# A change to a kernel

A Trainium2 kernel in Tile for eight cores. Each change is traced through the code before it is run; then its result is given, and at the end why.

## The inputs

From the reference program:

~~~python
kernel_name = 'mk_rec_standalone_d1_rec_r8_39ea29'
_drawn_inputs = setup_float32
def setup_float32(seed: int=0):
    np.random.seed(seed)
    _w = jnp.asarray
    def _rec_inputs():
        import jax
        import jax.numpy as jnp
        _rk = jax.random.key(0)
        r_features = jax.random.uniform(jax.random.fold_in(_rk, 1), (512, 2, 5128), jnp.float32, 0.0, 1)
        r_stm = 0.00782532 + 1.00527 * jax.random.normal(jax.random.fold_in(_rk, 2), (512, 2, 1), jnp.float32)
        return (r_features, r_stm)
    r_features, r_stm = _rec_inputs()
    def _L0_rec_setup():
        import jax, jax.numpy as jnp
        import numpy as np
        B, P, NUM_FEATURES, M = (512, 2, 5128, 512)
        key = jax.random.key(0)
        ks = jax.random.split(key, 8)
        return {'features': jax.random.uniform(ks[0], (B, P, NUM_FEATURES), dtype=jnp.float32), 'stm': jax.random.normal(ks[1], (B, P, 1), dtype=jnp.float32), 'W_ft': jax.random.normal(ks[2], (M, NUM_FEATURES), dtype=jnp.float32) * 0.01, 'b_ft': jax.random.normal(ks[3], (M,), dtype=jnp.float32) * 0.01, 'W1': jax.random.normal(ks[4], (32, 2 * M), dtype=jnp.float32) * 0.05, 'b1': jax.random.normal(ks[5], (32,), dtype=jnp.float32) * 0.05, 'W2': jax.random.normal(ks[6], (1, 32), dtype=jnp.float32) * 0.1, 'b2': jax.random.normal(ks[7], (1,), dtype=jnp.float32) * 0.1}
    _L0_rec_all = _L0_rec_setup()
    _L0_rec_in = {k: v for k, v in _L0_rec_all.items() if k in ('W_ft', 'b_ft', 'W1', 'b1', 'W2', 'b2')}
    del _L0_rec_all
    return {'r_features': r_features, 'r_stm': r_stm, 'L0_rec_W_ft': _L0_rec_in['W_ft'], 'L0_rec_b_ft': _L0_rec_in['b_ft'], 'L0_rec_W1': _L0_rec_in['W1'], 'L0_rec_b1': _L0_rec_in['b1'], 'L0_rec_W2': _L0_rec_in['W2'], 'L0_rec_b2': _L0_rec_in['b2']}
def setup_float32(seed=0):
    import zlib
    import numpy as np
    out = dict(_drawn_inputs(seed))
    spreads = {}
    factors = {'L0_rec_b_ft': 2.8}
    for name, (base, spread) in spreads.items():
        noise = np.random.default_rng([zlib.crc32(name.encode()), seed]).standard_normal(out[name].shape)
        drawn = base * np.exp(spread * noise) if base else spread * noise
        out[name] = jnp.asarray(drawn.astype(out[name].dtype))
    for name, factor in factors.items():
        out[name] = (out[name] * factor).astype(out[name].dtype)
    return out
def setup_inputs():
    return {k: jnp.asarray(v).astype(jnp.bfloat16) for k, v in setup_float32(0).items()}
~~~

## The kernel

This version passes the check below.

~~~python
from concourse import bass, mybir
from concourse.libnrt import (
    PhysicalAddress,
    get_dma_mask_from_physical,
    logical_to_physical_core_id,
)
from concourse.masks import make_identity
CHIP = 8
NODE = 128
AX = ("core_a", "core_b", "hbm")
KT = 5
FS = 641
PAIRS = [("A", 4), ("B", 6), ("C", 2)]
STEP = {0: ("s", 1, 0)}
for _j, (_n, _q) in enumerate(PAIRS):
    for _s in range(2):
        STEP[1 + 2 * _j + _s] = (_n, _q, _s)
def input_shard_spec():
    return {
        "L0_rec_W_ft": (None, AX),
        "r_stm": (AX, None, None),
    }
def _mask(src, dst, n):
    free = get_dma_mask_from_physical(src, dst)
    eng = [e for e in range(16) if free >> e & 1][:n]
    return sum(1 << e for e in eng), len(eng)
def kernel(tc, ins, outs):
    nc = tc.nc
    bf = mybir.dt.bfloat16
    f32 = mybir.dt.float32
    A = mybir.AluOpType
    ET = mybir.EngineType
    COPY = mybir.ActivationFunctionType.Copy
    X, W = ins["r_features"], ins["L0_rec_W_ft"]
    Xr = X[:, :, :].rearrange("b p f -> (b p) f")
    out = outs[0]
    with (
        tc.sbuf_pool(name="s", bufs=1) as pool,
        tc.psum_pool(name="ptb", bufs=2) as ptb,
        tc.psum_pool(name="pacc", bufs=3) as pacc,
        tc.psum_pool(name="pone", bufs=1) as pone,
    ):
        wn = pool.tile([128, 4, FS], bf, name="wn")
        xn = [pool.tile([128, 640], bf, name=f"xn{s}") for s in range(3)]
        xp = {n: pool.tile([128, 8, 160], bf, name=f"xp{n}") for n in "BC"}
        xo = pool.tile([128, 4, 160], bf, name="xo")
        xos = pool.tile([128, 4, 160], bf, name="xos")
        wt = pool.tile([128, KT, 512], bf, name="wt")
        xt = {i: pool.tile([128, KT, 128], bf, name=f"xt{i}") for i in (0, 1, 2, 7)}
        xtp = {n: pool.tile([128, KT, 256], bf, name=f"xtp{n}") for n in "BC"}
        part = [pool.tile([128, 512], bf, name=f"part{s}") for s in range(7)]
        slots = ["s"] + [f"{n}{j}" for n, _ in PAIRS for j in range(2)]
        recv = {n: pool.tile([128, 512], bf, name=f"recv{n}") for n in slots}
        sums = {n: pool.tile([128, 512], bf, name=f"sum{n}") for n in ("A", "SA", "B", "SAB")}
        ident = pool.tile([128, 128], bf, name="ident")
        diag = pool.tile([128, 128], bf, name="diag")
        junk = pool.tile([128, 512], bf, name="junk")
        xln = pool.tile([128, 8], bf, name="xln")
        xls = pool.tile([128, 9], bf, name="xls")
        xl9 = pool.tile([9, 128], bf, name="xl9")
        wl9 = pool.tile([9, 512], bf, name="wl9")
        wlr = pool.tile([1, 512], bf, name="wlr")
        stm_c = pool.tile([128, 1], bf, name="stm_c")
        stm_f = pool.tile([128, 1], f32, name="stm_f")
        stm_p = pool.tile([128, 4], bf, name="stm_p")
        stm_pf = pool.tile([128, 4], f32, name="stm_pf")
        w1n = pool.tile([32, 1024], bf, name="w1n")
        w1t = pool.tile([128, 8, 32], bf, name="w1t")
        b1r = pool.tile([1, 32], bf, name="b1r")
        b2r = pool.tile([1, 1], bf, name="b2r")
        w2c = pool.tile([32, 1], bf, name="w2c")
        ones = pool.tile([1, 64], bf, name="ones")
        warm = pool.tile([1, 64], bf, name="warm")
        l1 = [pool.tile([128, 2, 128], bf, name=f"l1{h}") for h in range(2)]
        l2 = pool.tile([32, 64], bf, name="l2")
        res = pool.tile([1, 64], bf, name="res")
        gat = pool.tile([1, 8, 64], bf, name="gat")
        red = [pone.tile([128, 2, 128], f32, name=f"red{h}") for h in range(2)]
        misc = pone.tile([128, 512], f32, name="misc")
        def xor(p, s):
            return (p | s) - (p & s)
        for mb in range(4):
            nc.sync.dma_start(out=wn[:, mb, :], in_=W[128 * mb : 128 * mb + 128, :])
        pid = nc.scalar.partition_id()
        f0 = pid * FS
        nc.scalar.dma_start(out=xn[0][:], in_=Xr[bass.ds(xor(pid, 1) * 128, 128), bass.ds(f0, 640)])
        pair = xor(pid & 6, 4) * 128
        for s in range(2):
            nc.scalar.dma_start(out=xn[1 + s][:], in_=Xr[bass.ds(pair + 128 * s, 128), bass.ds(f0, 640)])
        pid2 = nc.sync.partition_id()
        g0 = pid2 * FS
        def quarter(dst, row, n, i):
            nc.sync.dma_start(
                out=dst[32 * i : 32 * i + 32],
                in_=Xr[bass.ds(row, n), bass.ds(g0 + 160 * i, 160)].rearrange("(j b) c -> b j c", b=32),
            )
        for n, q in PAIRS[1:]:
            row = xor(pid2 & 6, q) * 128
            for i in range(4):
                quarter(xp[n], row, 256, i)
        stm = ins["r_stm"]
        for i in range(4):
            quarter(xo, pid2 * 128, 128, i)
        for i in range(4):
            nc.sync.dma_start(
                out=stm_p[32 * i : 32 * i + 32, :],
                in_=stm[:, :, :].rearrange("b p o -> (b p o)").rearrange("(j b) -> b j", b=32),
            )
        nc.sync.dma_start(out=stm_c[:], in_=stm[:, :, :].rearrange("b p o -> (b p) o"))
        nc.sync.dma_start(out=xln[:], in_=Xr[bass.ds(pid2 * 128, 128), 640 : 8 * FS : FS])
        nc.sync.dma_start(out=w1n[:], in_=ins["L0_rec_W1"][:, :])
        nc.sync.dma_start(out=wl9[8:9, :], in_=ins["L0_rec_b_ft"][:].unsqueeze(0))
        nc.sync.dma_start(out=b1r[:], in_=ins["L0_rec_b1"][:].unsqueeze(0))
        nc.sync.dma_start(out=b2r[:], in_=ins["L0_rec_b2"][:].unsqueeze(0))
        nc.sync.dma_start(out=w2c[:], in_=ins["L0_rec_W2"][:, :].rearrange("o k -> k o"))
        with (
            tc.manual_schedule(engines={ET.PE, ET.DVE, ET.Activation}),
            tc.collective(
                replica_groups=[list(range(8))],
                shared_outs=[r[:] for r in recv.values()] + [gat[:], wl9[0:8, :]],
                sems=9,
            ) as cc,
        ):
            nc.vector.memset(junk[:], 0.0)
            nc.vector.memset(ones[:], 1.0)
            nc.vector.memset(gat[:], 0.0)
            make_identity(nc, ident[:])
            nc.scalar.copy(warm[:], ones[:])
            for w in (512, 512, 512, 512, 256):
                nc.tensor.matmul(misc[:, 0:w], lhsT=junk[:, 0:128], rhs=junk[:, 0:w], start=True, stop=True)
            def transposes(src):
                v = src[:, 0:640].rearrange("p (c k) -> p k c", k=KT)
                t = ptb.tile([128, KT, 128], bf, name="tb")
                for k in range(KT):
                    nc.tensor.transpose(t[:, k, :], v[:, k], ident[:])
                return t
            def dve_xpose(dst, src):
                v = src[:].rearrange("p j (a k) -> p k j a", k=KT)
                for k in range(KT):
                    nc.vector.transpose(dst[:, k, :], v[:, k])
            def lhs(i, k):
                if i in xt:
                    return xt[i][:, k, :]
                s = (i - 3) % 2
                return xtp["B" if i < 5 else "C"][:, k, 128 * s : 128 * s + 128]
            def mm(i):
                a = pacc.tile([128, 512], f32, name="acc")
                for k in range(KT):
                    nc.tensor.matmul(a[:], lhsT=lhs(i, k), rhs=wt[:, k, :], start=k == 0, stop=k == KT - 1)
                return a
            def evac(i, a):
                nc.scalar.copy(part[i][:], a[:])
            def into_red(src, dg, last=False):
                for mb in range(4):
                    nc.tensor.matmul(
                        red[mb // 2][:, mb % 2, :], lhsT=src[:, 128 * mb : 128 * mb + 128], rhs=dg,
                        start=False, stop=last, skip_group_check=True,
                    )
            sem = {n: cc.sems[k] for k, n in enumerate(slots)}
            cnt = {}
            def send(steps):
                for arm in tc.SwitchCoreId([ET.Pool], n=2 * NODE):
                    par = arm.node_id_4 & 1
                    rank = arm.logical % CHIP
                    base = arm.logical % NODE - rank
                    src = arm.pa.phys % NODE
                    for i in steps:
                        n, q, s = STEP[i]
                        if n == "s":
                            to, slot = rank ^ 1, "s"
                        else:
                            to, slot = ((rank & 6) ^ q) + s, f"{n}{rank & 1}"
                        dst = logical_to_physical_core_id(base + to, par, trn_type="TRN2")
                        pa = PhysicalAddress.from_phys(dst)
                        mask, cnt[slot] = _mask(src, dst, 8 if q & 4 else 16)
                        cc.remote_dma(
                            recv[slot][:], part[i][:], remote_sem=sem[slot],
                            pid=pa.pnc, routing_id=pa.rid, dma_engine_mask=mask,
                        )
            def arrived(names):
                for n in names:
                    cc.wait_inc(sem[n], cnt[n], acquire=[recv[n][:]])
            def add(dst, x, y):
                nc.vector.tensor_tensor(dst[:], x[:], y[:], op=A.add)
            for mb in range(4):
                t = transposes(wn[:, mb, :])
                nc.vector.tensor_copy(wt[:, :, 128 * mb : 128 * mb + 128], t[:])
            t = transposes(xn[0])
            nc.vector.tensor_copy(xt[0][:, 0:2], t[:, 0:2])
            nc.scalar.copy(xt[0][:, 2:5], t[:, 2:5])
            t = transposes(xn[1])
            nc.vector.tensor_copy(xt[1][:], t[:])
            a0 = mm(0)
            for mb in range(4):
                nc.tensor.matmul(
                    misc[0:1, 128 * mb : 128 * mb + 128],
                    lhsT=wn[:, mb, 640:641], rhs=ident[:], start=True, stop=True,
                )
            evac(0, a0)
            t = transposes(xn[2])
            nc.vector.tensor_copy(xt[2][:], t[:])
            nc.scalar.copy(wlr[:], misc[0:1, :])
            cc.remote_dma_broadcast_einops(
                wl9[0:8, :], wlr[:], remote_sem=cc.sems[8], repeat="R p f -> S (R p) f"
            )
            dve_xpose(xtp["B"], xp["B"])
            a1 = mm(1)
            evac(1, a1)
            a2 = mm(2)
            evac(2, a2)
            dve_xpose(xtp["C"], xp["C"])
            a3 = mm(3)
            nc.scalar.copy(stm_pf[:], stm_p[:])
            evac(3, a3)
            send([0, 1, 2, 3])
            for j in range(4):
                nc.scalar.activation(xos[:, j, :], xo[:, j, :], COPY, scale=stm_pf[:, j : j + 1])
            a4 = mm(4)
            evac(4, a4)
            dve_xpose(xt[7], xos)
            arrived(("s", "A0", "A1"))
            nc.scalar.copy(stm_f[:], stm_c[:])
            nc.scalar.activation(xls[:, 0:8], xln[:], COPY, scale=stm_f[:, 0:1])
            nc.scalar.copy(xls[:, 8:9], stm_c[:])
            nc.scalar.activation(diag[:], ident[:], COPY, scale=stm_f[:, 0:1])
            add(sums["A"], recv["A0"], recv["A1"])
            add(sums["SA"], sums["A"], recv["s"])
            a5 = mm(5)
            evac(5, a5)
            a6 = mm(6)
            nc.vector.tensor_copy(part[6][:, 0:256], a6[:, 0:256])
            nc.scalar.copy(part[6][:, 256:512], a6[:, 256:512])
            send([4, 5, 6])
            for mb in range(4):
                for k in range(KT):
                    nc.tensor.matmul(
                        red[mb // 2][:, mb % 2, :], lhsT=wt[:, k, 128 * mb : 128 * mb + 128], rhs=xt[7][:, k, :],
                        start=(mb % 2 == 0 and k == 0), stop=False, skip_group_check=True,
                    )
            tl = ptb.tile([9, 128], bf, name="tb")
            nc.tensor.transpose(tl[:], xls[:], ident[:])
            nc.scalar.copy(xl9[:], tl[:])
            wtp = ptb.tile([128, 8, 32], bf, name="tb")
            for c in range(8):
                nc.tensor.transpose(wtp[:, c, :], w1n[:, 128 * c : 128 * c + 128], ident[0:32, 0:32])
            nc.scalar.copy(w1t[:], wtp[:])
            cc.wait_inc(cc.sems[8], 16, acquire=[wl9[0:8, :]])
            arrived(("B0", "B1", "C0", "C1"))
            add(sums["B"], recv["B0"], recv["B1"])
            add(sums["SAB"], sums["SA"], sums["B"])
            into_red(wl9, xl9[:])
            into_red(sums["SAB"], diag[:])
            for h in range(2):
                for n in ("C0", "C1"):
                    for mb in (2 * h, 2 * h + 1):
                        nc.tensor.matmul(
                            red[h][:, mb % 2, :], lhsT=recv[n][:, 128 * mb : 128 * mb + 128], rhs=diag[:],
                            start=False, stop=n == "C1", skip_group_check=True,
                        )
                nc.vector.tensor_scalar(l1[h][:], red[h][:], 0.0, 1.0, op0=A.max, op1=A.min)
            ps2 = misc[0:32, 0:64]
            nc.tensor.matmul(ps2, lhsT=b1r[:], rhs=ones[:], start=True, stop=False)
            for mb in range(4):
                for p in range(2):
                    nc.tensor.matmul(
                        ps2, lhsT=w1t[:, 4 * p + mb, :], rhs=l1[mb // 2][:, mb % 2, p::2],
                        start=False, stop=(mb == 3 and p == 1),
                    )
            nc.vector.tensor_scalar(l2[:], ps2, 0.0, 1.0, op0=A.max, op1=A.min)
            ps3 = pacc.tile([1, 64], f32, name="acc")
            nc.tensor.matmul(ps3[:], lhsT=b2r[:], rhs=ones[:], start=True, stop=False)
            nc.tensor.matmul(ps3[:], lhsT=w2c[:], rhs=l2[:], start=False, stop=True)
            nc.vector.tensor_copy(res[:], ps3[:])
            for arm in tc.SwitchCoreId([ET.Pool], n=2 * NODE):
                par = arm.node_id_4 & 1
                rank = arm.logical % CHIP
                base = arm.logical % NODE - rank
                dst = logical_to_physical_core_id(base, par, trn_type="TRN2")
                pa = PhysicalAddress.from_phys(dst)
                mask, n = _mask(arm.pa.phys % NODE, dst, 16)
                mask &= -mask
                cc.remote_dma(
                    gat[:, rank, :], res[:], remote_sem=cc.sems[7],
                    pid=pa.pnc, routing_id=pa.rid, dma_engine_mask=mask,
                )
            for arm in tc.SwitchCoreId([ET.Pool], n=2 * NODE):
                if arm.logical % CHIP == 0:
                    cc.wait_inc(cc.sems[7], 8, acquire=[gat[:]])
        nc.sync.dma_start(out=out[:, :].rearrange("(x n) o -> x (n o)", x=1), in_=gat[:].rearrange("p r n -> p (r n)"))
~~~

## The check

Each version is built for the chip and then run in the instruction-level simulator with its race detector on. The run must end, and the outputs must be finite and agree with the reference within bounds. A version can fail by a data race, a semaphore race, a deadlock, NaN or inf, wrong values, a read of memory that it has not written, or a refusal by the build. The simulator fills memory that was never written with NaN and refuses most reads of bytes that still belong to an earlier tile. Tile gives a tile its slot at its first write; tiles of one tag take their slots in the order in which the code first writes them, while other ready work may be reordered; a deadlock over slots is found when the kernel is built.

## Change 1, to the kernel above

~~~diff
--- before.py
+++ after.py
@@ -11,10 +11,8 @@
 KT = 5
 FS = 641
 PAIRS = [("A", 4), ("B", 6), ("C", 2)]
-STEP = {0: ("s", 1, 0)}
-for _j, (_n, _q) in enumerate(PAIRS):
-    for _s in range(2):
-        STEP[1 + 2 * _j + _s] = (_n, _q, _s)
+STEP = {2 * _j + _s: (_n, _q, _s) for _j, (_n, _q) in enumerate(PAIRS) for _s in range(2)}
+STEP[6] = ("s", 1, 0)
 def input_shard_spec():
     return {
         "L0_rec_W_ft": (None, AX),
@@ -36,35 +34,37 @@
     out = outs[0]
     with (
         tc.sbuf_pool(name="s", bufs=1) as pool,
-        tc.psum_pool(name="ptb", bufs=2) as ptb,
+        tc.psum_pool(name="ptb", bufs=3) as ptb,
         tc.psum_pool(name="pacc", bufs=3) as pacc,
         tc.psum_pool(name="pone", bufs=1) as pone,
     ):
         wn = pool.tile([128, 4, FS], bf, name="wn")
-        xn = [pool.tile([128, 640], bf, name=f"xn{s}") for s in range(3)]
+        xn = [pool.tile([128, 640], bf, name=f"xn{s}") for s in range(2)]
         xp = {n: pool.tile([128, 8, 160], bf, name=f"xp{n}") for n in "BC"}
+        xb = pool.tile([128, 4, 160], bf, name="xb")
         xo = pool.tile([128, 4, 160], bf, name="xo")
         xos = pool.tile([128, 4, 160], bf, name="xos")
         wt = pool.tile([128, KT, 512], bf, name="wt")
-        xt = {i: pool.tile([128, KT, 128], bf, name=f"xt{i}") for i in (0, 1, 2, 7)}
-        xtp = {n: pool.tile([128, KT, 256], bf, name=f"xtp{n}") for n in "BC"}
-        part = [pool.tile([128, 512], bf, name=f"part{s}") for s in range(7)]
-        slots = ["s"] + [f"{n}{j}" for n, _ in PAIRS for j in range(2)]
-        recv = {n: pool.tile([128, 512], bf, name=f"recv{n}") for n in slots}
-        sums = {n: pool.tile([128, 512], bf, name=f"sum{n}") for n in ("A", "SA", "B", "SAB")}
+        xt = [pool.tile([128, KT, 128], bf, name=f"xt{i}") for i in range(8)]
+        part = [pool.tile([128, 512], bf, name=f"part{s}") for s in range(6)]
+        part += [pool.tile([128, 256], bf, name=f"part6{h}") for h in range(2)]
+        recv = {f"{n}{j}": pool.tile([128, 512], bf, name=f"recv{n}{j}") for n, _ in PAIRS for j in range(2)}
+        recv |= {f"s{h}": pool.tile([128, 256], bf, name=f"recvs{h}") for h in range(2)}
+        slots = list(recv)
+        sums = {n: pool.tile([128, 512], bf, name=f"sum{n}") for n in ("A", "B", "AB", "C", "ABC")}
         ident = pool.tile([128, 128], bf, name="ident")
         diag = pool.tile([128, 128], bf, name="diag")
         junk = pool.tile([128, 512], bf, name="junk")
-        xln = pool.tile([128, 8], bf, name="xln")
-        xls = pool.tile([128, 9], bf, name="xls")
-        xl9 = pool.tile([9, 128], bf, name="xl9")
+        xln = pool.tile([32, 4, 8], bf, name="xln")
+        xls = pool.tile([32, 4, 32], bf, name="xls")
+        xl9 = pool.tile([32, 128], bf, name="xl9")
         wl9 = pool.tile([9, 512], bf, name="wl9")
-        wlr = pool.tile([1, 512], bf, name="wlr")
+        wlr = pool.tile([4, 128], bf, name="wlr")
         stm_c = pool.tile([128, 1], bf, name="stm_c")
         stm_f = pool.tile([128, 1], f32, name="stm_f")
         stm_p = pool.tile([128, 4], bf, name="stm_p")
         stm_pf = pool.tile([128, 4], f32, name="stm_pf")
-        w1n = pool.tile([32, 1024], bf, name="w1n")
+        w1n = pool.tile([128, 8, 32], bf, name="w1n")
         w1t = pool.tile([128, 8, 32], bf, name="w1t")
         b1r = pool.tile([1, 32], bf, name="b1r")
         b2r = pool.tile([1, 1], bf, name="b2r")
@@ -76,40 +76,37 @@
         res = pool.tile([1, 64], bf, name="res")
         gat = pool.tile([1, 8, 64], bf, name="gat")
         red = [pone.tile([128, 2, 128], f32, name=f"red{h}") for h in range(2)]
-        misc = pone.tile([128, 512], f32, name="misc")
         def xor(p, s):
             return (p | s) - (p & s)
         for mb in range(4):
             nc.sync.dma_start(out=wn[:, mb, :], in_=W[128 * mb : 128 * mb + 128, :])
         pid = nc.scalar.partition_id()
         f0 = pid * FS
-        nc.scalar.dma_start(out=xn[0][:], in_=Xr[bass.ds(xor(pid, 1) * 128, 128), bass.ds(f0, 640)])
         pair = xor(pid & 6, 4) * 128
         for s in range(2):
-            nc.scalar.dma_start(out=xn[1 + s][:], in_=Xr[bass.ds(pair + 128 * s, 128), bass.ds(f0, 640)])
+            nc.scalar.dma_start(out=xn[s][:], in_=Xr[bass.ds(pair + 128 * s, 128), bass.ds(f0, 640)])
         pid2 = nc.sync.partition_id()
         g0 = pid2 * FS
-        def quarter(dst, row, n, i):
-            nc.sync.dma_start(
-                out=dst[32 * i : 32 * i + 32],
-                in_=Xr[bass.ds(row, n), bass.ds(g0 + 160 * i, 160)].rearrange("(j b) c -> b j c", b=32),
-            )
+        def quarters(dst, row, n):
+            for i in range(4):
+                nc.sync.dma_start(
+                    out=dst[32 * i : 32 * i + 32],
+                    in_=Xr[bass.ds(row, n), bass.ds(g0 + 160 * i, 160)].rearrange("(j b) c -> b j c", b=32),
+                )
         for n, q in PAIRS[1:]:
-            row = xor(pid2 & 6, q) * 128
-            for i in range(4):
-                quarter(xp[n], row, 256, i)
-        stm = ins["r_stm"]
+            quarters(xp[n], xor(pid2 & 6, q) * 128, 256)
+        quarters(xb, xor(pid2, 1) * 128, 128)
+        quarters(xo, pid2 * 128, 128)
+        stm = ins["r_stm"][:, :, :].rearrange("b p o -> (b p o)")
         for i in range(4):
-            quarter(xo, pid2 * 128, 128, i)
+            nc.sync.dma_start(out=stm_p[32 * i : 32 * i + 32, :], in_=stm.rearrange("(j b) -> b j", b=32))
+        nc.sync.dma_start(out=stm_c[:], in_=stm.unsqueeze(1))
+        for j in range(4):
+            nc.sync.dma_start(out=xln[:, j, :], in_=Xr[bass.ds(pid2 * 128 + 32 * j, 32), 640 : 8 * FS : FS])
+        nc.sync.dma_start(out=wl9[8:9, :], in_=ins["L0_rec_b_ft"][:].unsqueeze(0))
+        w1v = ins["L0_rec_W1"][:, :].rearrange("n (c i a) -> i n c a", i=4, a=32)
         for i in range(4):
-            nc.sync.dma_start(
-                out=stm_p[32 * i : 32 * i + 32, :],
-                in_=stm[:, :, :].rearrange("b p o -> (b p o)").rearrange("(j b) -> b j", b=32),
-            )
-        nc.sync.dma_start(out=stm_c[:], in_=stm[:, :, :].rearrange("b p o -> (b p) o"))
-        nc.sync.dma_start(out=xln[:], in_=Xr[bass.ds(pid2 * 128, 128), 640 : 8 * FS : FS])
-        nc.sync.dma_start(out=w1n[:], in_=ins["L0_rec_W1"][:, :])
-        nc.sync.dma_start(out=wl9[8:9, :], in_=ins["L0_rec_b_ft"][:].unsqueeze(0))
+            nc.sync.dma_start(out=w1n[32 * i : 32 * i + 32], in_=w1v[i])
         nc.sync.dma_start(out=b1r[:], in_=ins["L0_rec_b1"][:].unsqueeze(0))
         nc.sync.dma_start(out=b2r[:], in_=ins["L0_rec_b2"][:].unsqueeze(0))
         nc.sync.dma_start(out=w2c[:], in_=ins["L0_rec_W2"][:, :].rearrange("o k -> k o"))
@@ -118,42 +115,39 @@
             tc.collective(
                 replica_groups=[list(range(8))],
                 shared_outs=[r[:] for r in recv.values()] + [gat[:], wl9[0:8, :]],
-                sems=9,
+                sems=len(slots) + 2,
             ) as cc,
         ):
             nc.vector.memset(junk[:], 0.0)
             nc.vector.memset(ones[:], 1.0)
             nc.vector.memset(gat[:], 0.0)
+            nc.vector.memset(xls[:], 0.0)
             make_identity(nc, ident[:])
             nc.scalar.copy(warm[:], ones[:])
+            idle = pacc.tile([128, 512], f32, name="acc")
             for w in (512, 512, 512, 512, 256):
-                nc.tensor.matmul(misc[:, 0:w], lhsT=junk[:, 0:128], rhs=junk[:, 0:w], start=True, stop=True)
+                nc.tensor.matmul(idle[:, 0:w], lhsT=junk[:, 0:128], rhs=junk[:, 0:w], start=True, stop=True)
             def transposes(src):
                 v = src[:, 0:640].rearrange("p (c k) -> p k c", k=KT)
                 t = ptb.tile([128, KT, 128], bf, name="tb")
                 for k in range(KT):
                     nc.tensor.transpose(t[:, k, :], v[:, k], ident[:])
                 return t
-            def dve_xpose(dst, src):
-                v = src[:].rearrange("p j (a k) -> p k j a", k=KT)
-                for k in range(KT):
-                    nc.vector.transpose(dst[:, k, :], v[:, k])
-            def lhs(i, k):
-                if i in xt:
-                    return xt[i][:, k, :]
-                s = (i - 3) % 2
-                return xtp["B" if i < 5 else "C"][:, k, 128 * s : 128 * s + 128]
-            def mm(i):
+            def dve_xpose(i, src):
+                v = src.rearrange("p j (a k) -> p k j a", k=KT)
+                for k in range(KT):
+                    nc.vector.transpose(xt[i][:, k, :], v[:, k])
+            def mm(i, lo=0, hi=512):
                 a = pacc.tile([128, 512], f32, name="acc")
                 for k in range(KT):
-                    nc.tensor.matmul(a[:], lhsT=lhs(i, k), rhs=wt[:, k, :], start=k == 0, stop=k == KT - 1)
+                    nc.tensor.matmul(
+                        a[:, 0 : hi - lo], lhsT=xt[i][:, k, :], rhs=wt[:, k, lo:hi], start=k == 0, stop=k == KT - 1
+                    )
                 return a
-            def evac(i, a):
-                nc.scalar.copy(part[i][:], a[:])
-            def into_red(src, dg, last=False):
-                for mb in range(4):
-                    nc.tensor.matmul(
-                        red[mb // 2][:, mb % 2, :], lhsT=src[:, 128 * mb : 128 * mb + 128], rhs=dg,
+            def into_red(src, dg, h, last=False):
+                for m in range(2):
+                    nc.tensor.matmul(
+                        red[h][:, m, :], lhsT=src[:, 128 * m : 128 * m + 128], rhs=dg,
                         start=False, stop=last, skip_group_check=True,
                     )
             sem = {n: cc.sems[k] for k, n in enumerate(slots)}
@@ -165,9 +159,9 @@
                     base = arm.logical % NODE - rank
                     src = arm.pa.phys % NODE
                     for i in steps:
-                        n, q, s = STEP[i]
+                        n, q, s = STEP[min(i, 6)]
                         if n == "s":
-                            to, slot = rank ^ 1, "s"
+                            to, slot = rank ^ 1, f"s{i - 6}"
                         else:
                             to, slot = ((rank & 6) ^ q) + s, f"{n}{rank & 1}"
                         dst = logical_to_physical_core_id(base + to, par, trn_type="TRN2")
@@ -177,100 +171,91 @@
                             recv[slot][:], part[i][:], remote_sem=sem[slot],
                             pid=pa.pnc, routing_id=pa.rid, dma_engine_mask=mask,
                         )
-            def arrived(names):
+            def arrived(*names):
                 for n in names:
                     cc.wait_inc(sem[n], cnt[n], acquire=[recv[n][:]])
             def add(dst, x, y):
                 nc.vector.tensor_tensor(dst[:], x[:], y[:], op=A.add)
+            def half_of(src, h):
+                return src[:, 256 * h : 256 * h + 256]
             for mb in range(4):
                 t = transposes(wn[:, mb, :])
                 nc.vector.tensor_copy(wt[:, :, 128 * mb : 128 * mb + 128], t[:])
             t = transposes(xn[0])
-            nc.vector.tensor_copy(xt[0][:, 0:2], t[:, 0:2])
-            nc.scalar.copy(xt[0][:, 2:5], t[:, 2:5])
+            nc.vector.tensor_copy(xt[0][:], t[:])
             t = transposes(xn[1])
-            nc.vector.tensor_copy(xt[1][:], t[:])
-            a0 = mm(0)
-            for mb in range(4):
-                nc.tensor.matmul(
-                    misc[0:1, 128 * mb : 128 * mb + 128],
-                    lhsT=wn[:, mb, 640:641], rhs=ident[:], start=True, stop=True,
-                )
-            evac(0, a0)
-            t = transposes(xn[2])
-            nc.vector.tensor_copy(xt[2][:], t[:])
-            nc.scalar.copy(wlr[:], misc[0:1, :])
+            nc.scalar.copy(xt[1][:], t[:])
+            tw = ptb.tile([4, 128], f32, name="tb")
+            nc.tensor.matmul(tw[:], lhsT=wn[:, :, 640], rhs=ident[:], start=True, stop=True)
+            nc.scalar.copy(wlr[:], tw[:])
             cc.remote_dma_broadcast_einops(
-                wl9[0:8, :], wlr[:], remote_sem=cc.sems[8], repeat="R p f -> S (R p) f"
+                wl9[0:8, :], wlr[:], remote_sem=cc.sems[len(slots)], repeat="R p f -> S R (p f)"
             )
-            dve_xpose(xtp["B"], xp["B"])
-            a1 = mm(1)
-            evac(1, a1)
-            a2 = mm(2)
-            evac(2, a2)
-            dve_xpose(xtp["C"], xp["C"])
-            a3 = mm(3)
+            for i in range(2, 6):
+                n = "BC"[(i - 2) // 2]
+                s = i % 2
+                dve_xpose(i, xp[n][:, 4 * s : 4 * s + 4, :])
+            for i in range(4):
+                a = mm(i)
+                nc.scalar.copy(part[i][:], a[:])
+            send([0, 1, 2, 3])
             nc.scalar.copy(stm_pf[:], stm_p[:])
-            evac(3, a3)
-            send([0, 1, 2, 3])
+            a = mm(4)
+            nc.scalar.copy(part[4][:], a[:])
             for j in range(4):
                 nc.scalar.activation(xos[:, j, :], xo[:, j, :], COPY, scale=stm_pf[:, j : j + 1])
-            a4 = mm(4)
-            evac(4, a4)
-            dve_xpose(xt[7], xos)
-            arrived(("s", "A0", "A1"))
+            dve_xpose(6, xb[:])
             nc.scalar.copy(stm_f[:], stm_c[:])
-            nc.scalar.activation(xls[:, 0:8], xln[:], COPY, scale=stm_f[:, 0:1])
-            nc.scalar.copy(xls[:, 8:9], stm_c[:])
+            a = mm(5)
+            nc.scalar.copy(part[5][:], a[:])
             nc.scalar.activation(diag[:], ident[:], COPY, scale=stm_f[:, 0:1])
+            dve_xpose(7, xos[:])
+            arrived("A0", "A1", "B0", "B1")
             add(sums["A"], recv["A0"], recv["A1"])
-            add(sums["SA"], sums["A"], recv["s"])
-            a5 = mm(5)
-            evac(5, a5)
-            a6 = mm(6)
-            nc.vector.tensor_copy(part[6][:, 0:256], a6[:, 0:256])
-            nc.scalar.copy(part[6][:, 256:512], a6[:, 256:512])
-            send([4, 5, 6])
+            add(sums["B"], recv["B0"], recv["B1"])
+            add(sums["AB"], sums["A"], sums["B"])
+            nc.vector.transpose(w1t[:].rearrange("p c n -> p (c n)"), w1n[:].rearrange("p c n -> p (c n)"))
+            nc.vector.tensor_tensor(
+                xls[:, :, 0:8], xln[:], stm_p[0:32, :].unsqueeze(2).to_broadcast([32, 4, 8]), op=A.mult
+            )
+            nc.vector.tensor_copy(xls[:, :, 8], stm_p[0:32, :])
+            nc.vector.transpose(xl9[:], xls[:].rearrange("b j a -> b (j a)"))
+            for h in range(2):
+                a = mm(6, 256 * h, 256 * h + 256)
+                nc.scalar.copy(part[6 + h][:], a[:, 0:256])
+            send([4, 5, 6, 7])
             for mb in range(4):
                 for k in range(KT):
                     nc.tensor.matmul(
                         red[mb // 2][:, mb % 2, :], lhsT=wt[:, k, 128 * mb : 128 * mb + 128], rhs=xt[7][:, k, :],
                         start=(mb % 2 == 0 and k == 0), stop=False, skip_group_check=True,
                     )
-            tl = ptb.tile([9, 128], bf, name="tb")
-            nc.tensor.transpose(tl[:], xls[:], ident[:])
-            nc.scalar.copy(xl9[:], tl[:])
-            wtp = ptb.tile([128, 8, 32], bf, name="tb")
-            for c in range(8):
-                nc.tensor.transpose(wtp[:, c, :], w1n[:, 128 * c : 128 * c + 128], ident[0:32, 0:32])
-            nc.scalar.copy(w1t[:], wtp[:])
-            cc.wait_inc(cc.sems[8], 16, acquire=[wl9[0:8, :]])
-            arrived(("B0", "B1", "C0", "C1"))
-            add(sums["B"], recv["B0"], recv["B1"])
-            add(sums["SAB"], sums["SA"], sums["B"])
-            into_red(wl9, xl9[:])
-            into_red(sums["SAB"], diag[:])
-            for h in range(2):
-                for n in ("C0", "C1"):
-                    for mb in (2 * h, 2 * h + 1):
-                        nc.tensor.matmul(
-                            red[h][:, mb % 2, :], lhsT=recv[n][:, 128 * mb : 128 * mb + 128], rhs=diag[:],
-                            start=False, stop=n == "C1", skip_group_check=True,
-                        )
+            cc.wait_inc(cc.sems[len(slots)], 16, acquire=[wl9[0:8, :]])
+            arrived("C0", "C1", "s0", "s1")
+            add(sums["C"], recv["C0"], recv["C1"])
+            add(sums["ABC"], sums["AB"], sums["C"])
+            for h in range(2):
+                into_red(half_of(wl9, h), xl9[0:9, :], h)
+            for h in range(2):
+                into_red(half_of(sums["ABC"], h), diag[:], h)
+            ps2t = pacc.tile([128, 512], f32, name="acc")
+            ps2 = ps2t[0:32, 0:64]
+            nc.tensor.matmul(ps2, lhsT=b1r[:], rhs=ones[:], start=True, stop=False)
+            for h in range(2):
+                into_red(recv[f"s{h}"], diag[:], h, True)
                 nc.vector.tensor_scalar(l1[h][:], red[h][:], 0.0, 1.0, op0=A.max, op1=A.min)
-            ps2 = misc[0:32, 0:64]
-            nc.tensor.matmul(ps2, lhsT=b1r[:], rhs=ones[:], start=True, stop=False)
             for mb in range(4):
                 for p in range(2):
                     nc.tensor.matmul(
                         ps2, lhsT=w1t[:, 4 * p + mb, :], rhs=l1[mb // 2][:, mb % 2, p::2],
                         start=False, stop=(mb == 3 and p == 1),
                     )
+            ps3t = pacc.tile([128, 512], f32, name="acc")
+            ps3 = ps3t[0:1, 0:64]
+            nc.tensor.matmul(ps3, lhsT=b2r[:], rhs=ones[:], start=True, stop=False)
             nc.vector.tensor_scalar(l2[:], ps2, 0.0, 1.0, op0=A.max, op1=A.min)
-            ps3 = pacc.tile([1, 64], f32, name="acc")
-            nc.tensor.matmul(ps3[:], lhsT=b2r[:], rhs=ones[:], start=True, stop=False)
-            nc.tensor.matmul(ps3[:], lhsT=w2c[:], rhs=l2[:], start=False, stop=True)
-            nc.vector.tensor_copy(res[:], ps3[:])
+            nc.tensor.matmul(ps3, lhsT=w2c[:], rhs=l2[:], start=False, stop=True)
+            nc.vector.tensor_copy(res[:], ps3)
             for arm in tc.SwitchCoreId([ET.Pool], n=2 * NODE):
                 par = arm.node_id_4 & 1
                 rank = arm.logical % CHIP
@@ -280,10 +265,10 @@
                 mask, n = _mask(arm.pa.phys % NODE, dst, 16)
                 mask &= -mask
                 cc.remote_dma(
-                    gat[:, rank, :], res[:], remote_sem=cc.sems[7],
+                    gat[:, rank, :], res[:], remote_sem=cc.sems[len(slots) + 1],
                     pid=pa.pnc, routing_id=pa.rid, dma_engine_mask=mask,
                 )
             for arm in tc.SwitchCoreId([ET.Pool], n=2 * NODE):
                 if arm.logical % CHIP == 0:
-                    cc.wait_inc(cc.sems[7], 8, acquire=[gat[:]])
+                    cc.wait_inc(cc.sems[len(slots) + 1], 8, acquire=[gat[:]])
         nc.sync.dma_start(out=out[:, :].rearrange("(x n) o -> x (n o)", x=1), in_=gat[:].rearrange("p r n -> p (r n)"))
~~~

### Trace

1. Diff, in order.
- STEP renumbered: 0–5 are A, B, C pairs; 6 is "s", sent in two halves.
- ptb goes from 2 to 3 buffers; `misc` is dropped.
- xn has two tiles; xb is added; xt is a list of 8; part is 6×512 plus 2×256; recv s becomes s0/s1; new sums; xln/xls/xl9/wlr/w1n are reshaped.
- DMAs: `quarters`, xb, stm, xln by j, w1n by i.
- sems becomes `len(slots) + 2`; xls gets a memset; `idle` comes from pacc.
- dve_xpose, mm(lo, hi), into_red(h) and send slots change.
- The W column goes through `tw`, with a new einops string.
- Order of sends, waits and adds changes; xl9 and w1t come from VectorE transposes; ps2 moves to pacc.

2. PSUM. tb is 5·128·2 = 1280 B, so one bank each: 3. acc is 2048 B: 3 banks. red0 and red1 are 1024 B each, padded to a bank: 2. The total is 8, exactly the 8 banks the Trainium skill gives for PSUM. `tw` is 512 B of f32 inside a tb slot. It fits.

3. STEP and operands. j=0: 0→("A",4,0), 1→("A",4,1); j=1: 2, 3→B; j=2: 4, 5→C. xn[0], xn[1] hold rows `pair + 128 * s` with xor 4, so xt[0], xt[1] are A. The loop `range(2, 6)`: i=2 gives B, s=0, j 0:4; i=3 gives B, s=1, j 4:8; i=4 and 5 give C. Target `((rank & 6) ^ q) + s` is the owner of those rows. xt[6] comes from xb, rows of `xor(pid2, 1)`, and goes to `rank ^ 1`. `STEP[min(i, 6)]` for i=6, 7 gives slots s0, s1; part[6], part[7] are 256 wide, as are recvs0 and recvs1. All match.

4. Feature order. The PE route puts feature 5c+k on partition c. The VectorE route puts 160i+5a+k on partition 32i+a, which is 5(32i+a)+k. Both agree with wt, so mixing them is sound.

5. Semaphores. slots = A0, A1, B0, B1, C0, C1, s0, s1: indices 0–7. The broadcast uses 8, gat uses 9, and ten are requested. Is any shared? Each slot has one sender: for A0 at a receiver, the even core of the opposite pair; for s0, rank^1. `cnt` for A and B is filled by `send([0, 1, 2, 3])`, whose arms cover both parities, before `arrived("A0", "A1", "B0", "B1")`; C and s are filled by the second send before their wait. No KeyError and no mixed increments.

6. Deadlock across cores? The first wait needs only sends 0–3, which precede it on every core. The second needs 4–7, which follow only the first wait. mm(6) needs xt[6], from xb, with no remote input. The chain is acyclic.

7. Local order. PE: junk, transposes of W (4 tb tiles), xn0, xn1, tw, mm(0..5), mm(6) twice, red, tail. tb tile 4 needs tile 1 read by VectorE, which does nothing earlier that waits on PE. `tw` (7th) needs tile 4 drained by the VectorE copy into wt. ScalarE: warm, xt[1], wlr, part0–3, stm_pf, part4, xos, stm_f, part5, diag, part6, part7. VectorE: transposes 2–5, 6, then 7 after xos; xos waits on part[4], hence mm(4), hence xt[4], already issued. acc order is idle, a0…a5, two halves of 6, ps2t, ps3t; each predecessor is drained earlier in the streams. No cycle.

8. wlr. `lhsT=wn[:, :, 640]` is [128, 4] with column step 641; rhs is the identity, so tw[mb, f] = W[128mb+f, 640]. Flattened (p f) gives index 128mb+f, the correct 512 row. In the new string the destination is `S R (p f)`: sender R writes row R of wl9[0:8], 512 = 4·128. Before, `(R p) f` with p=1 gave the same rows. Does the wait of 16 still fit? The destination count and source count are unchanged; how the helper picks engines is not printed, so nothing here shows a change. This stays a residual risk.

9. xl9. xln[b, j, r] = X[row 32j+b, 640+641r]; 8·641 = 5128, so r runs 0–7. stm_p[b, j] on partitions 0–31 is stm[32j+b], matching. The product fills columns 0:8, the stm copy fills column 8, and 9:32 come from `nc.vector.memset(xls[:], 0.0)`. Block transpose: xl9[a, 32j+b] = xls[b, j, a]. Rows 0–8 are read. Nothing is unwritten, and both inputs start in quadrant 0, so the Trainium skill's two-input quadrant hang does not apply. Row 8 of wl9 is b_ft, times stm: correct.

10. w1t. w1n[32i+n, c, a] = W1[n, 128c+32i+a]. Transposing each 32×32 block gives w1t[32i+a, c, n] = W1[n, 128c+32i+a]. That is the layout `w1t[:, 4 * p + mb, :]` expects. The input is 128×256 bf16, both divisible by 32; every quarter of w1n is written by its DMA.

11. red accumulation. Each red[h] owns a bank. `start` fires at mb even, k=0 only; mb odd finds clear bits and overwrites, then adds. The Trainium skill describes this first-flag-only use as valid for disjoint columns. wl9, ABC and s then add without start. ABC covers A, B, C; s0 feeds red[0], s1 feeds red[1]; own data comes from xt[7]. Eight contributions in total. wl9 and the partials are each multiplied by stm once (xl9 or diag); xt[7] uses xos, scaled by stm_pf: consistent.

12. ps2 opens its group before the red matmuls, in another bank, so no flags are cleared. ps3 has a separate bank again, so VectorE reading ps2 does not meet PE writing ps3. Does early bias lose anything? ps2 is the only group in its bank until read. Closed.

13. Precision. ABC rounds to bf16 before PE, where C was formerly added in fp32. Sums are of order 0.4, so rounding is around 1e-3 before a clip and small weights: comparable to the earlier SAB chain.

14. gat on rank 0: memset precedes VectorE work that feeds rank 0's sends; every other core waits on data from rank 0 (A, B, C or s) before its gat send. Ordered.

15. Weighing. No fault was found. The riskiest new access is the reshaped broadcast from [4, 128] with its fixed wait of 16; `cc.wait_inc(cc.sems[len(slots)], 16, acquire=[wl9[0:8, :]])` closes it if the helper's count follows destinations alone. Second is the builder's acceptance of the new transposes and the broadcast operand. The forecast is a pass.

Verdict before the run: it passes the check (chance of passing: 76 in 100).

### Result

The version passed the check.

## Why change 1 passed

A near version read memory that it had not written, or went out of bounds:

~~~text
concourse.bass_interp.WorkerFailure: Worker process crashed during simulation: 1 (exit code 1), 2 (exit code 1), 3 (exit code 1), 4 (exit code 1), 5 (exit code 1), 7 (exit code 1), 8 (exit code 1)
Worker 1 raised RuntimeError: Attempt to read data for sbuf tensor xt2_117 (id: 17) accessed memory that's uninitialized
(The other workers' errors are in this exception's `raised`, and on stderr.)
~~~

From that version to this one:

~~~diff
--- before.py
+++ after.py
@@ -192,11 +192,11 @@
                 wl9[0:8, :], wlr[:], remote_sem=cc.sems[len(slots)], repeat="R p f -> S R (p f)"
             )
-            for i in range(4):
-                a = mm(i)
-                nc.scalar.copy(part[i][:], a[:])
             for i in range(2, 6):
                 n = "BC"[(i - 2) // 2]
                 s = i % 2
                 dve_xpose(i, xp[n][:, 4 * s : 4 * s + 4, :])
+            for i in range(4):
+                a = mm(i)
+                nc.scalar.copy(part[i][:], a[:])
             send([0, 1, 2, 3])
             nc.scalar.copy(stm_pf[:], stm_p[:])
~~~

The easiest place to break was the order in which `xt[2]` and `xt[3]` are written and read. PE, DVE and Activation run under `tc.manual_schedule`, and change 1 replaces inline calls with two loops. `mm(i)` for i = 2, 3 uses `lhsT=xt[i][:, k, :]`. The only writers of those tiles are `nc.vector.transpose(xt[i][:, k, :], v[:, k])`, called from `for i in range(2, 6):`. This version runs that loop first, so each matmul follows its writer in the code and gets its dependency.

The near version differs only in the order of the two loops. There `mm(2)` is traced before anything has written `xt[2]`, so the read has no earlier write to wait for. Its message names exactly that tile: "sbuf tensor xt2_117 ... accessed memory that's uninitialized". `xt[0]` and `xt[1]` escape because their copies stand above both loops. The rule comes from the message and the code's order: in straight code, with no dependency added by hand, a read does not wait for a write traced after it.

The broadcast also holds: with `repeat=` each of eight senders adds 2 to every receiver's semaphore, which makes the 16 waited for.

On a chip. No chip run of this version is shown, and a pass in the simulator leaves that open.

The trace in hindsight. The forecast was right. Step 7 decided it with "mm(4), hence xt[4], already issued" and lists VectorE's transposes 2–5 before the rest, though it never asks whether `mm(2)` and `mm(3)` come after their writers; it names no such risk. Step 6's "The first wait needs only sends 0–3, which precede it" treats `cc.wait_inc` as a wait in the stream; it only declares a count, and later accesses of the acquired `recv` tiles wait. The acyclic finding still stands. Step 8 left the 16 open: a push adds 2 per sender, 8 × 2 = 16, independent of the string's shape. Step 12 says that ps2 opens its group "before the red matmuls"; in the code the matmuls of `xt[7]`, `wl9` and `sums["ABC"]` into `red` stand before it, and only those of `s0` and `s1` follow. Its conclusion holds, because ps2 lies in another bank. Step 15 ranked that broadcast as the riskiest access; the near version shows that the tile order, which the step does not list, is one that breaks. The pass settles the builder doubts.

To carry over. When inline calls under a manual schedule are regrouped into loops, check for each tile index that the loop which writes it stands before the loop which reads it.
